# A change to a kernel

A Trainium2 kernel in Tile. Each change is traced through the code before it is run; then its result is given, and at the end why.

## The inputs

From the reference program:

~~~python
kernel_name = 'mk_gnn_ffn_d1_gnn_r16_7a6314'
~~~

The reference program's inputs, by name, type and shape:

~~~text
x: float32 [3125, 256]
src: int32 [103125]
dst: int32 [103125]
L0_gnn_W1: float32 [256, 256]
L0_gnn_b1: float32 [256]
L0_gnn_W2: float32 [256, 256]
L0_gnn_b2: float32 [256]
L0_gnn_prelu_a: float32 []
L0_ffn_gate_w: float32 [256, 8]
L0_ffn_gate_b: float32 [8]
L0_ffn_W1: float32 [8, 256, 512]
L0_ffn_b1: float32 [8, 512]
L0_ffn_W2: float32 [8, 512, 256]
L0_ffn_b2: float32 [8, 256]
~~~

## The kernel

This version passes the check below. Parts that the changes do not touch are left out, as marked.

~~~python
from contextlib import ExitStack
import concourse.bass as bass
import concourse.tile as tile
from concourse import mybir
from concourse.masks import make_identity
from concourse._compat import with_exitstack
F32 = mybir.dt.float32
FR = mybir.dt.float32r
BF = mybir.dt.bfloat16
F16 = mybir.dt.float16
I32 = mybir.dt.int32
AF = mybir.ActivationFunctionType
# ... lines 13 to 20 left out
NT = 25
# ... lines 22 to 54 left out
):
# ... lines 56 to 61 left out
    NT = -(-N // P)
# ... lines 63 to 75 left out
    keep = ctx.enter_context(tc.tile_pool(name="keep", bufs=1))
# ... lines 77 to 89 left out
    acc = keep.tile([P, NT, D + 1], F32, name="acc")
# ... lines 91 to 97 left out
    ps_a = scat.enter_context(tc.tile_pool(name="ps_a", bufs=2, space=bass.MemoryType.PSUM))
# ... lines 99 to 194 left out
    before = []
    for g in range(NG):
# ... lines 197 to 211 left out
        now = []
        for c in range(G):
# ... lines 214 to 220 left out
            for o in now:
# ... lines 222 to 228 left out
            now.append(d)
        before = now
# ... lines 231 to 235 left out
    with tc.tile_pool(name="ablk", bufs=2) as ap_, tc.tile_pool(name="cw_", bufs=2) as cwk, tc.tile_pool(
        name="at", bufs=4
    ) as atp, tc.tile_pool(name="ps_t", bufs=2, space=bass.MemoryType.PSUM) as ps_t, tc.tile_pool(
# ... lines 239 to 241 left out
    ) as ps_p:
        TG = 4
        groups = [list(range(a, min(a + TG, NT))) for a in range(0, NT, TG)]
        def conv(layer):
            wd = D + 1 if layer == 0 else D
            for h in range(NT):
# ... lines 248 to 256 left out
                def turned(g):
# ... lines 258 to 260 left out
                    at = atp.tile([P, TG, P], F32, name="at")
                    nc.scalar.copy(at[:, : len(g), :], pt[:, : len(g), :])
                    return at
                pe = ps_e.tile([P, D + 1], F32, name="pe")
                nxt = turned(groups[0])
                for i, g in enumerate(groups):
                    at = nxt
                    if i + 1 < len(groups):
                        nxt = turned(groups[i + 1])
                    for j, n in enumerate(g):
                        nc.tensor.matmul(
                            pe[:, :wd], at[:, j, :], xw[:, n, :wd], start=(n == 0), stop=(n == NT - 1)
# ... lines 273 to 279 left out
                for n in range(NT):
# ... lines 281 to 284 left out
                    if h == 0:
                        nc.vector.tensor_copy(acc[:, n, :wd], po[:, :wd])
                    else:
                        nc.vector.tensor_tensor(acc[:, n, :wd], po[:, :wd], acc[:, n, :wd], op=ALU.add)
        conv(0)
        nc.vector.tensor_scalar(inv_n, acc[:, :, D], 1.0, None, op0=ALU.max)
# ... lines 291 to 294 left out
        for t in range(NT):
            u = cwk.tile([P, D], F32, name="u")
            nc.vector.scalar_tensor_tensor(
                u, acc[:, t, :D], inv_n[:, t : t + 1], gb[0], op0=ALU.mult, op1=ALU.add
# ... lines 299 to 313 left out
    def prepare(ts):
# ... lines 315 to 317 left out
        for j, t in enumerate(ts):
# ... lines 319 to 321 left out
            nc.vector.scalar_tensor_tensor(
                u, acc[:, t, :D], inv_n[:, t : t + 1], gb[1], op0=ALU.mult, op1=ALU.add
# ... lines 324 to 327 left out
            nc.vector.tensor_tensor(acc[:, t, :D], xt, o, op=ALU.add)
            xf = wk.tile([P, D], F32, name="xf")
            layernorm(xf, acc[:, t, :D], wk)
# ... lines 331 to 359 left out
        for j, t in enumerate(ts):
# ... lines 361 to 366 left out
            nc.vector.tensor_tensor(acc[:, t, :D], pb, acc[:, t, :D], op=ALU.add)
        return xfT, cw
    def experts(ts, xfT, cw):
        n = len(ts)
        w = n * P
        for e in range(E):
# ... lines 373 to 382 left out
            for j, t in enumerate(ts):
                py = ps_y.tile([P, D], F32, name="py")
# ... lines 385 to 389 left out
                nc.vector.scalar_tensor_tensor(
                    acc[:, t, :D], py, cw[:, j, e : e + 1], acc[:, t, :D], op0=ALU.mult, op1=ALU.add
                )
        for t in ts:
            r = rows_of(t)
            nc.sync.dma_start(out[t * P : t * P + r, :], acc[0:r, t, :D])
    blocks = [list(range(a, min(a + TB, NT))) for a in range(0, NT, TB)]
    ready = prepare(blocks[0])
    for i, ts in enumerate(blocks):
        now = ready
        if i + 1 < len(blocks):
            ready = prepare(blocks[i + 1])
        experts(ts, *now)
# ... lines 403 to 407 left out
def _main(ctx, tc, nc, a, out, seen):
    def pool(name, bufs, side="left", **kw):
        return tc.tile_pool(name=name, bufs=bufs, side=side, **kw)
    def apart(now, before, why):
        for o in before:
            tc.declare_no_dep(now.ins, o.ins, reason=why)
        before.append(now)
# ... lines 415 to 517 left out
    def norm_b(c):
        xt = xts.pop(c)
# ... lines 520 to 634 left out
    def advance(k):
        while mms and k:
            if next(mms[0], 0) == 0:
                mms.pop(0)
            else:
                k -= 1
    for b in range(13):
# ... lines 642 to 659 left out
        build(b, k2s.pop(b), step)
# ... lines 661 to 706 left out
    def to_nodes(c, steps):
        c0, w = CH[c]
        acc = [ps_a.tile([P, 512], F32, name=f"acc{k}") for k in range(2)]
        pd = ps_p.tile([P, 512], F32, name="pd", tag="pp")
        for g in range(5):
            ab, ar = ready.pop(g) if c == 0 and g in ready else spread(c0, w, g)
# ... lines 713 to 715 left out
            for q in range(5):
                t = 5 * g + q
                m = P if t < 24 else NR
                for k in range(2):
                    for j in range(2):
                        nc.tensor.matmul(acc[k][:, 0:w], efH[0:m, t, j, k * P : k * P + P], ar[0:m, q, 0:w],
                                         start=(t == 0 and j == 0), stop=(t == NT - 1 and j == 1))
            nc.tensor.matmul(pd[:, 0:w], ones, dp[:, 0:w], start=(g == 0), stop=(g == 4))
            if steps:
                steps.pop(0)()
# ... lines 726 to 730 left out
        for k in range(2):
            gf = wk2.tile([P, 512], F32, name="gf")
            nc.vector.tensor_tensor(gf[:, 0:w], acc[k][:, 0:w], drow[:, 0:w], op=ALU.mult)
# ... lines 734 to 792 left out
    for b in range(13):
        k = 2 if b < 12 else 1
        c0, w = 256 * b, 128 * k
        acc = [ps_a.tile([P, 512], F32, name=f"acc{q}") for q in range(k)]
        for n0 in (0, 10, 20):
# ... lines 798 to 805 left out
            for q in range(k):
                m = P if k == 2 else NR
                for n in range(nn):
                    for j in range(2):
                        v = slice(0, D) if j == 0 else slice(D + 2, W)
                        nc.tensor.matmul(acc[q][0:m, 0:D], ar[:, n, q * P : q * P + m], xw2[:, n0 + n, v],
                                         start=(n0 + n + j == 0), stop=(n0 + n == NT - 1 and j == 1))
        for q in range(k):
            split_ef(2 * b + q, P if k == 2 else NR, acc[q][:, 0:D], None)
# ... lines 815 to 912 left out
    def store(early=False):
        while stores:
            o, i = stores.pop(0)
# ... lines 916 to 930 left out
    def finish1(b, accs):
        k, t, r = span(b)
        u = F[b][1][0:r, 0:k]
        for q in range(k):
            nc.vector.scalar_tensor_tensor(u[:, q], accs[q][0:r, 0:D], dinv[0:r, t + q : t + q + 1], u[:, q],
                                           op0=ALU.mult, op1=ALU.add)
            yield
        xf = gn.tile([P, 2, D], F32, name="xf", bufs=2)
        nc.scalar.activation(xf[0:r, 0:k], u, AF.Relu, scale=-1.0)
        F[b].append(xf)
    def finish2(b):
        k, t, r = span(b)
        xt, lb, xf = F[b]
        u, x2 = lb[0:r, 0:k], xt[0:r, 0:k]
        nc.vector.scalar_tensor_tensor(u, xf[0:r, 0:k], oma[0:r], u, op0=ALU.mult, op1=ALU.add)
        yield
        nc.vector.tensor_tensor(x2, u, x2, op=ALU.add)
        yield
        stores.append((rows_of(out, b), x2))
        st2 = gn.tile([P, 2, 6], F32, name="st2", bufs=2)
        mv2 = gn.tile([P, 2, 2], F32, name="mv2", bufs=2)
        for q in range(k):
            nc.vector.bn_stats(st2[0:r, q], x2[:, q])
            yield
        for q in range(k):
            nc.vector.bn_aggr(mv2[0:r, q], st2[0:r, q])
            yield
        F[b].append(mv2)
# ... lines 959 to 964 left out
    def finish3(b):
        k, t, r = span(b)
        xt, lb, xf, mv2, rs2 = F[b]
        nc.vector.reciprocal(rs2[0:r, 0:k], rs2[0:r, 0:k])
        yield
        for q in range(k):
            nc.vector.tensor_scalar(xf[0:r, q], xt[0:r, q], mv2[0:r, q, 0:1], rs2[0:r, q : q + 1],
                                    op0=ALU.subtract, op1=ALU.mult)
            yield
        stores.append((rows_of(lnd[:, 0:D], b), xf[0:r, 0:k]))
# ... lines 975 to 984 left out
    def finish4(b):
        k, t, r = span(b)
        xfT, pt = F[b]
        nc.vector.tensor_tensor(xfT[:, 1, 0:k, :, 0:r], pt[:, 0:k, :, 0:r], xfT[:, 0, 0:k, :, 0:r], op=ALU.subtract)
        yield
# ... lines 990 to 1000 left out
    def finish5(b):
        k, t, r = span(b)
        pg = F.pop(b)
        nc.vector.tensor_tensor(lgA[0:r, t : t + k], pg[0:r, 0:k], gateb[0:r, None].to_broadcast([r, k, E]), op=ALU.add)
        yield
# ... lines 1006 to 1075 left out
        pos = gw.tile([P, GT, 2], F32, name="pos")[:, 0:k]
        nc.vector.tensor_reduce(pos, mp, AX.X, ALU.add)
        yield 200
        si = gw.tile([P, GT, 2], I32, name="si")[:, 0:k]
        nc.vector.tensor_scalar(si, pos, 1.0 / P, -63.5 / P, op0=ALU.mult, op1=ALU.add)
        yield 100
        sf = sfA[:, i : i + k]
        nc.vector.tensor_copy(sf, si)
        yield 100
        nc.vector.scalar_tensor_tensor(p2A[:, i : i + k], sf[:, :, :, None].to_broadcast([P, k, 2, 2]), float(-P),
                                       pos[:, :, :, None].to_broadcast([P, k, 2, 2]), op0=ALU.mult, op1=ALU.add)
        yield 100
    sq2 = gc.tile([P, NT, 2, 2], F16, name="sq2")
    now = [0]
    def places(n, early):
        s0, s1 = (0, EARLY) if early else (EARLY, SLOTS)
        pc = ps_q.tile([P, E], F32, name="pc", tag="pp")
        nc.tensor.matmul(pc, oneb, base[-1][:, 0], start=True, stop=True)
        yield None
        f = gw.tile([P, 1, E], F32, name="f")
        fi = gw.tile([P, E], I32, name="fi")
        nc.vector.tensor_scalar(fi, pc, 1.0 / P, (-63.5 if early else 63.5) / P, op0=ALU.mult, op1=ALU.add)
        yield 80
        nc.vector.tensor_copy(f[:, 0], fi)
        yield 80
        if not early:
            nc.vector.tensor_tensor(f, f, used, op=ALU.subtract)
            yield 80
        le = gw.tile([P, E, E], F32, name="le")
        nc.vector.tensor_tensor(le, lo, f.to_broadcast([P, E, E]), op=ALU.mult)
        yield 130
        cend = gw.tile([P, 1, E], F32, name="cend")
        nc.vector.tensor_reduce(cend[:, 0, :], le, AX.X, ALU.add)
        yield 130
        S7, ns = E - 1, s1 - s0
        past = gw.tile([1, SLOTS - EARLY, S7], BF, name="past")[:, 0:ns]
        nc.vector.tensor_tensor(past, sl_f[:, 0:ns].to_broadcast([1, ns, S7]),
                                cend[0:1, :, 0:S7].to_broadcast([1, ns, S7]), op=ALU.is_ge)
        yield 7 * ns + 60
        se = gw.tile([1, SLOTS - EARLY], F32, name="se")[:, 0:ns]
        nc.vector.tensor_reduce(se, past, AX.X, ALU.add)
        yield 7 * ns + 60
        nc.vector.tensor_copy(tabs[:, s0:s1], se)
        nc.vector.tensor_tensor(cend, cend, f, op=ALU.subtract)
        yield 150
        if early:
            nc.vector.tensor_scalar(used, cend, -1.0, float(EARLY), op0=ALU.mult, op1=ALU.add)
            yield 80
            nc.vector.tensor_scalar(used, used, 0.0, None, op0=ALU.max)
            yield 80
            nc.vector.tensor_tensor(used, used, f, op=ALU.min)
            yield 80
        else:
            nc.vector.tensor_tensor(cend, cend, used, op=ALU.subtract)
            yield 80
        par = gw.tile([P, 2, E], BF, name="par")
        nc.vector.tensor_copy(par[:, 0], used[:, 0])
        nc.vector.tensor_copy(par[:, 1], cend[:, 0])
        yield 150
        ms = gw.tile([P, 2 * NT, 2], F32, name="ms")[:, 0 : 2 * n]
        for q0 in range(0, 2 * n, 26):
            k = min(26, 2 * n - q0)
            mp = big([k, 2, E], BF)
            mk = mkA[:, 0:n].rearrange("p t j e -> p (t j) e")[:, q0 : q0 + k, None]
            nc.vector.tensor_tensor(mp, mk.to_broadcast([P, k, 2, E]), par[:, None].to_broadcast([P, k, 2, E]),
                                    op=ALU.mult)
            yield 280
            nc.vector.tensor_reduce(ms[:, q0 : q0 + k], mp, AX.X, ALU.add)
            yield 480
        sf = sfA[:, 0:n].rearrange("p t j -> p (t j)")
        nc.vector.tensor_tensor(ms[:, :, 0], sf, ms[:, :, 0], op=ALU.is_ge if early else ALU.is_lt)
        yield 120
        nc.vector.scalar_tensor_tensor(ms[:, :, 0], ms[:, :, 0], 1000.0, sf, op0=ALU.mult, op1=ALU.add)
        yield 120
        nc.vector.tensor_tensor(sq2[:, 0:n].rearrange("p t j o -> p (t j) o"), ms[:, :, 0:1].to_broadcast([P, 2 * n, 2]),
                                ms[:, :, 1:2].to_broadcast([P, 2 * n, 2]), op=ALU.add)
        yield 150
        if early:
            pl = ps_t.tile([P, SLOTS], F32, name="pl", tag="pt4")
        else:
# ... lines 1156 to 1162 stand in the diff
                yield None
            sum_up()
            listing(m0, s0, s1, 2 * n)
            made.append((m0, now[0]))
            yield 750
        yield None
        sum_up()
        yield None
        listed(pl, s0, s1)
        yield 500
    CE = 5
    ohs = {}
    def listing(m0, s0, s1, last):
        m1 = min(m0 + CE, last)
        ns, m = s1 - s0, m1 - m0
        def pairs(ap, n):
            return ap.rearrange("p t j o -> p (t j) o")[:, m0:m1, None, :].to_broadcast([P, m, n // 2, 2])
        def io(n):
            return iof[:, 0:n].rearrange("p (a b) -> p a b", b=2)[:, None].to_broadcast([P, m, n // 2, 2])
        def split(ap):
            return ap.rearrange("p m (a b) -> p m a b", b=2)
        oP = big([CE, P], F16)[:, 0:m]
        nc.vector.tensor_tensor(split(oP), io(P), pairs(p2A, P), op=ALU.is_equal)
        oS = gw.tile([P, CE, SLOTS - EARLY], F16, name="oS", bufs=4)[:, 0:m, 0:ns]
        nc.vector.tensor_tensor(split(oS), io(ns), pairs(sq2, ns), op=ALU.is_equal)
        nc.vector.tensor_tensor(split(oS), split(oS), pairs(v2A, ns), op=ALU.mult)
        ohs[m0] = oP, oS, m, ns, last
    def listing_mm(m0, pl):
        oP, oS, m, ns, last = ohs.pop(m0)
        for q in range(m):
            nc.tensor.matmul(pl[:, 0:ns], oP[:, q], oS[:, q], start=(m0 + q == 0), stop=(m0 + q == last - 1))
    def listed(pl, s0, s1):
        ns = s1 - s0
        gt = gw.tile([P, SLOTS - EARLY], F32, name="lgt")[:, 0:ns]
        nc.vector.tensor_scalar(gt, pl[:, 0:ns], 0.0, None, op0=ALU.is_gt)
        eq = gw.tile([P, SLOTS - EARLY], F32, name="leq")[:, 0:ns]
        nc.vector.tensor_scalar(eq, pl[:, 0:ns], 0.0, None, op0=ALU.is_equal)
        nc.vector.scalar_tensor_tensor(gt, pl[:, 0:ns], float(MID), gt, op0=ALU.add, op1=ALU.subtract)
        nc.vector.tensor_copy(giA[:, s0:s1], gt)
        nc.vector.scalar_tensor_tensor(aiA[:, s0:s1], eq, float(N), gt, op0=ALU.mult, op1=ALU.add)
    def fetch_rows(s):
        xg = xg_pool.tile([P, D + E], F32, name="xg", bufs=XB)
        d = nc.gpsimd.indirect_dma_start(
            out=xg, out_offset=None, in_=lnd, in_offset=bass.IndirectOffsetOnAxis(ap=giA[:, s : s + 1], axis=0)
        )
        if s < EARLY:
            early_reads.append(d)
            for g in late_stores:
                tc.declare_no_dep(d.ins, g.ins, reason="the early tiles are of earlier tokens")
        rows[s] = xg
    rows, xTs, hbs, hTs = {}, {}, {}, {}
    parts = [(b, t0) for b in range(13) for t0 in (0, 9, 18)]
    abs_, ars = {}, {}
    def load(c):
        b, t0 = parts[c]
        tt = min(9, NT - t0)
        w = P * span(b)[0]
        ab = abp.tile([P, 2304], BF, name="ab2")[:, 0 : 9 * w].rearrange("p (n c) -> p n c", n=9)
        nc.sync.dma_start_transpose(ab[:, 0:tt, :], AT[256 * b : 256 * b + w, t0 * P : (t0 + tt) * P])
        abs_[c] = ab
    def convert(c):
        b, t0 = parts[c]
        tt = min(9, NT - t0)
        w = P * span(b)[0]
        ab = abs_.pop(c)
        ar = arp.tile([P, 2304], FR, name="ar2").rearrange("p (n c) -> p n c", n=9)
        h = tt if c >= 26 else (2 * tt + 1) // 3
        nc.scalar.copy(ar[:, 0:h, 0:w], ab[:, 0:h, :])
# ... lines 1231 to 1240 stand in the diff
                for j in range(2):
                    nc.tensor.matmul(acc[q][:, 0:D], ar[0:m, n, q * P : q * P + P], efH[0:m, t, j],
                                     start=(t + j == 0), stop=(t == NT - 1 and j == 1))
    ET = mybir.EngineType
    evs = {}
    def load_regs(s, n):
        _, v = nc.values_load_multi_w_load_instructions(
            tabs[0:1, s : s + n], engines=[ET.PE, ET.DVE], min_val=0, max_val=E - 1,
            skip_runtime_bounds_check_because="a count of at most E - 1 comparisons",
        )
        for q in range(n):
            evs[s + q] = v[q]
    def turn_x1(s):
        xg = rows[s]
        pt = ps_t.tile([P, 4, P], F32, name="pt4", tag="pt4")
        for j in range(2):
            nc.tensor.transpose(pt[:, j], xg[:, j * P : j * P + P], identf)
        xTs[s] = pt
    sched = ExitStack()
    sched.enter_context(tc.manual_schedule(engines={ET.PE, ET.DVE, ET.SP, ET.Activation}))
    for c in range(2):
        load(c)
    convert(0)
    load(2)
    convert(1)
    accs = {}
    BUD = (2700, 2700, 2700)
    early_done = []
    def work():
        for i, k, at in ((0, 8, 17), (8, 4, 23), (12, 4, 29)):
            yield "at", at
            yield from gates(i, k)
        yield from places(16, True)
        for s in range(0, EARLY, 8):
            load_regs(s, min(8, EARLY - s))
        for s in range(XB):
            fetch_rows(s)
        early_done.append(now[0]); print("EARLYDONE", now[0])
        yield "at", TX + 6
        yield from gates(16, 9)
        yield from places(NT, False)
    todo = work()
    wait = [0]
    left = [0]
    def pull(c, one=False):
        now[0] = c
        while c >= wait[0] and left[0] > 0:
            try:
                w = next(todo)
# ... lines 1290 to 1296 stand in the diff
                left[0] -= w + (0 if one else 80)
                if one:
                    break
        return True
    def mix(c, *gens):
        for g in gens:
            for _ in g:
                pull(c, True)
    TX = len(parts)
    for c, (b, t0) in enumerate(parts):
        u, j = divmod(c, 3)
        p1 = u - 1 if u >= 1 else None
        p2 = u - 2 if u >= 2 else None
        if j == 0:
            accs[b] = bank[2 * (u % 2) :][: span(b)[0]]
            before1(b)
        if c + 3 < len(parts):
            load(c + 3)
# ... lines 1315 to 1349 stand in the diff
            turn_x1(1)
    s2.close()
    efp.close()
    fp = ExitStack()
    fc = fp.enter_context(pool("fc", 1, "right", reuse_waits="tile"))
    fh = fp.enter_context(pool("fh", HB, "right", reuse_waits="tile"))
    fw = fp.enter_context(pool("fw", 2, "right", reuse_waits="tile"))
    W2 = fc.tile([P, E, 2, 4, D], FR, name="W2")
    b2c8 = fc.tile([P, E, D], F32, name="b2c8")
    def turn_x2(s):
        pt = xTs[s]
        xT = fw.tile([P, 2, 2, P], FR, name="xT")
        nc.scalar.copy(xT[:, 0], pt[:, 0:2])
        nc.vector.tensor_tensor(xT[:, 1], pt[:, 0:2], xT[:, 0], op=ALU.subtract)
        xTs[s] = xT
        nc.vector.tensor_copy(wcol[:, s : s + 1], rows.pop(s)[:, bass.ds(evs[s] + D, 1)])
        n = s + XB
        if n < (EARLY if s < EARLY else SLOTS):
            fetch_rows(n)
    def turn_x(s):
        turn_x1(s)
        turn_x2(s)
    def hidden(s, hb):
        e = evs[s]
        xT = xTs.pop(s)
        ph = bank[2 + s % 2]
        i = 0
        for k in range(2):
            for wj, xj in ((0, 0), (0, 1), (1, 0)):
                nc.tensor.matmul(ph, xT[:, xj, k], W1[:, bass.ds(e, 1), wj, k].rearrange("p a b -> p (a b)"),
                                 start=(i == 0), stop=(i == 5))
                i += 1
        nc.vector.tensor_tensor(hb, ph, b1c8[:, bass.ds(e, 1)].rearrange("p a b -> p (a b)"), op=ALU.add)
        hbs[s] = hb
    def gelu(s):
        nc.scalar.activation(hbs[s], hbs[s], AF.Gelu)
    def turn_h(s):
        hb = hbs.pop(s)
        pt = ps_t.tile([P, 4, P], F32, name="pt4", tag="pt4")
        for j in range(4):
            nc.tensor.transpose(pt[:, j], hb[:, j * P : j * P + P], identf)
        hT = fl.tile([P, 2, 4, P], FR, name="hT")
        nc.scalar.copy(hT[:, 0], pt)
        nc.vector.tensor_tensor(hT[:, 1], pt, hT[:, 0], op=ALU.subtract)
        hTs[s] = hT
    def result(s):
        hT = hTs.pop(s)
        e = evs.pop(s)
        py = bank[s % 2][:, 0:D]
        i = 0
        for k in range(4):
            for wj, xj in ((0, 0), (0, 1), (1, 0)):
                nc.tensor.matmul(py, hT[:, xj, k], W2[:, bass.ds(e, 1), wj, k].rearrange("p a b -> p (a b)"),
                                 start=(i == 0), stop=(i == 11))
                i += 1
        yo = fl.tile([P, D], F32, name="yo", bufs=3)
        nc.vector.tensor_tensor(yo, py, b2c8[:, bass.ds(e, 1)].rearrange("p a b -> p (a b)"), op=ALU.add)
        nc.scalar.activation(yo, yo, AF.Copy, scale=wcol[:, s : s + 1])
        nc.gpsimd.indirect_dma_start(
            out=out, out_offset=bass.IndirectOffsetOnAxis(ap=aiA[:, s : s + 1], axis=0), in_=yo, in_offset=None,
            compute_op=ALU.add, bounds_check=N - 1, oob_is_err=False,
        )
    turn_x2(0)
    turn_x2(1)
    mix(TX, finish1(12, accs.pop(12)))
    def early(s):
        hidden(s, fh.tile([P, H], F32, name="hb"))
        turn_x(s + 2)
        for e in (0, 1, 2) if s == 0 else (s + 2,):
            if e < E:
                load_w(W2, a["ffn_W2"], slice(e, e + 1), nc.sync)
        store()
        if s == E - 1:
            nc.sync.dma_start(b2c8, bcast(a["ffn_b2"], E * D).rearrange("p (e h) -> p e h", e=E))
    more = {
        0: lambda s: turn(11),
        1: lambda s: (mix(s, finish4(11)), mix(s, finish2(12))),
        2: lambda s: (logits(11), root(12), mix(s, finish5(11)), mix(s, finish3(12))),
        3: lambda s: turn(12),
        4: lambda s: mix(s, finish4(12)),
        5: lambda s: (logits(12), mix(s, finish5(12))),
    }
    for s in range(HB):
        early(s)
        left[0] = 500
        if s in more:
            more[s](TX + s)
        pull(TX + s)
# ... lines 1438 to 1451 left out
    def some(i):
        for _ in range(3):
            if late is None and not pull(TX + HB + i, True):
# ... lines 1455 to 1457 left out
    for i in range(0, SLOTS + 1):
        known = EARLY if late is None or i < late + 2 else SLOTS
        left[0] = BX
# ... lines 1461 to 1486 left out
        if late is not None and i == late + 1:
            while turned < max(EARLY, nxt + 2):
# ... lines 1489 to 1550 left out
~~~

## The check

Each version is built for the chip and then run in the instruction-level simulator with its race detector on. The run must end, and the outputs must be finite and agree with the reference within bounds. A version can fail by a data race, a semaphore race, a deadlock, NaN or inf, wrong values, a read of memory that it has not written, or a refusal by the build. The simulator fills memory that was never written with NaN and refuses most reads of bytes that still belong to an earlier tile. Tile gives a tile its slot at its first write; tiles of one tag take their slots in the order in which the code first writes them, while other ready work may be reordered; a deadlock over slots is found when the kernel is built. The race detector takes semaphore waits and drains, with what follows from them, as order. Queue order serves between TensorE's matmuls and transposes, except in the row-tile case below; on another engine it does not order a compute instruction's write after an earlier compute instruction's read, whatever the distance. It also counts as data races, when nothing orders them, two engines on one PSUM bank and 32-partition quadrant, reads included; two matmuls from different row tiles of one tiling mode into one bank and quadrant; and two Pool instructions in which different Q7 cores both read or both write the same 16 partitions, the cores being counted from each operand's start partition. A wait on an engine's compute instruction covers its earlier compute instructions. Most reads of SBUF or PSUM bytes last written under another tensor's name are refused, padding included.

## Change 1, to the kernel above

~~~diff
--- before.py
+++ after.py
@@ -1156,7 +1156,7 @@
             pl = ps_q.tile([P, SLOTS], F32, name="pl", tag="pp")
         made = []
         def sum_up():
-            while made and made[0][1] < now[0]:
+            while made and made[0][1] <= now[0] - 0.5:
                 listing_mm(made.pop(0)[0], pl)
         for m0 in range(0, 2 * n, CE):
             if len(made) == 4:
@@ -1231,10 +1231,12 @@
         if h < tt:
             nc.vector.tensor_copy(ar[:, h:tt, 0:w], ab[:, h:tt, :])
         ars[c] = ar
-    def products(c, acc):
+    def products(c, acc, between):
         b, t0 = parts[c]
         ar = ars.pop(c)
         for q in range(span(b)[0]):
+            if q:
+                between()
             for n in range(min(9, NT - t0)):
                 t = t0 + n
                 m = P if t < 24 else NR
@@ -1290,7 +1292,7 @@
             except StopIteration:
                 return False
             if w is None:
-                wait[0] = c + 1
+                wait[0] = c + 0.5
             elif type(w) is tuple:
                 wait[0] = max(wait[0], w[1])
             else:
@@ -1315,35 +1317,36 @@
         store(c <= 32)
         if c + 2 < len(parts):
             convert(c + 2)
-        products(c, accs[b])
-        left[0] = BUD[j] if c < 29 else 6000
+        left[0] = 1500
+        products(c, accs[b], lambda: pull(c))
+        left[0] = 2000 if c < 29 else 2500
         if j == 0:
             if p2 is not None:
                 turn(p2)
             if p1 is not None:
-                mix(c, finish1(p1, accs.pop(p1)))
+                mix(c + 0.5, finish1(p1, accs.pop(p1)))
             if u < 8:
                 load_w(W1, a["ffn_W1"], slice(u, u + 1), nc.scalar)
             if u == 8:
                 nc.scalar.dma_start(b1c8, bcast(a["ffn_b1"], E * H).rearrange("p (e h) -> p e h", e=E))
         if j == 1:
             if p2 is not None:
-                mix(c, finish4(p2))
+                mix(c + 0.5, finish4(p2))
                 logits(p2)
             if p1 is not None:
-                mix(c, finish2(p1))
+                mix(c + 0.5, finish2(p1))
         if j == 2:
             before2(b)
             if p1 is not None:
                 root(p1)
             if p2 is not None:
-                mix(c, finish5(p2))
+                mix(c + 0.5, finish5(p2))
             if 1 <= u < 9:
                 split_w(W1, u - 1, nc.gpsimd)
-            pull(c)
+            pull(c + 0.5)
             if p1 is not None:
-                mix(c, finish3(p1))
-        pull(c)
+                mix(c + 0.5, finish3(p1))
+        pull(c + 0.5)
         if c == 37:
             assert early_done, (c, early_done)
             turn_x1(0)
~~~

### Trace

1. Hunks in order.
- `sum_up`: the test on the creation time of a `made` entry becomes `<= now[0] - 0.5`. It decides when `listing_mm` is issued into `pl` (tag `pt4` early, tag `pp` late), and so how long `oP` and `oS` live.
- `products` takes `between` and calls it before `q == 1`. It lies between the matmuls into `acc[0]` and those into `acc[1]`.
- `pull`: after `yield None`, `wait[0] = c + 0.5`.
- Main loop: `left[0] = 1500`, then products with `pull(c)` inside, then `left[0]` of 2000 or 2500. All later `mix` and `pull` calls of the part use `c + 0.5`.

2. Half-step clock, `sum_up`. Can an entry be left in `made` when `listed` runs? An entry made at now = 30 is followed by `yield None` with wait = 30.5. The resume has now >= 30.5, and 30 <= 30.0 pops it. An entry made at 30.5 gets wait 31, and at 31 the test is 30.5 <= 30.5. All values are exact halves. The final `yield None; sum_up()` therefore empties the list.

3. The live count of `oP` and `oS`. `if len(made) == 4: yield None` then `sum_up()` stands before each `listing`. After the None, every entry is at least 0.5 old, so all four go. At most four `oS` are live against `bufs=4`. The bound is that of the old text. The slot count behind `big` is left out, but the number of live `oP` tiles does not rise.

4. The later phases. `pull(TX + s)` and `pull(TX + HB + i, True)` pass integers. With wait = c + 0.5 the next admitted call is c + 1, as with the old c + 1. On integers, `<= now - 0.5` and `< now` agree. `mix(s, ...)` in `more` is called with TX + s, so it sets `now[0]` to the same integer as the following `pull(TX + s)`. These places are unaffected.

5. Accumulation groups. `between` sits between q = 0 and q = 1. Part c = 15 (u = 5) uses `bank[2]` and `bank[3]`. The work generator writes only `pc` and `pl`, from `ps_q` and `ps_t`. Could its `start=True` clear bits of an open `acc` group? The Trainium skill's PSUM page limits the clear to the bank holding the output, crossed with the written quadrants. Two live tiles are in different banks. The groups of `acc` already stayed open over three parts with other matmuls in between. No harm there.

6. Part with span 1: b = 12, c = 36, 37, 38. `for q in range(1)` never calls `between`, so the 1500 is overwritten unused. Each of these parts has 2500. The assertion at c = 37 needs `early_done`. From c = 29 on the parts up to 35 give up to 4000 each and 36 and 37 give 2500 each, about 33000 in all, before the costs of `mix`, which the printed `pull` does not charge. `places(16, True)` costs 7 listings at 750 = 5250, two `mp` chunks at 760 = 1520, 500 at the end and about 2000 of small steps plus 80 per step. The parts of `gates` left out cannot be summed. Nothing printed suggests that the assertion trips.

7. `pt4` and `pp` slots. `turn(p2)` at j == 0 is read by `finish4(p2)` at j == 1. An early `pl` may lie beside it. No cycle shows in the printed lines. The slot counts of `ps_q` and `ps_t` are left out.

8. Now the moved start of the work. `work` begins with `for i, k, at in ((0, 8, 17), (8, 4, 23), (12, 4, 29))`, `yield "at", at`, `yield from gates(i, k)`. First trip: at c = 0, `between` calls `pull(0)`, `next(todo)` gives ("at", 17), and wait[0] = 17. Until c = 16 nothing more runs: 16.5 >= 17 is false.

9. What must be written before `gates(0, 8)`? It treats tiles 0 to 7. Their logits come from `finish5(b)`: `nc.vector.tensor_tensor(lgA[0:r, t : t + k], pg[0:r, 0:k], ...)`, with two tiles per block, as 13 blocks cover 25 tiles. Tiles 6 and 7 belong to b = 3. `finish5(p2)` runs at j == 2 with p2 = u - 2, that is at c = 3(b + 2) + 2 = 3b + 8. For b = 3 this is c = 17, exactly the `at` value. For `gates(8, 4)` the last block is b = 5, c = 23. For `gates(12, 4)` it is b = 7, c = 29. The three thresholds have no margin.

10. Old order at c = 17: `products` without any pull, `before2`, `root`, then `mix(c, finish5(3))`. The generator issues its `lgA` write before its first yield, and only that yield leads to `pull(17)`. So `gates(0, 8)` was issued after the write of `lgA[:, 6:8]`.

11. New order at c = 17: divmod(17, 3) = (5, 2), span(5) = 2. `left[0] = 1500`, `products(17, ...)`, q = 1, `between()` → `pull(17)`. The test `17 >= 17 and 1500 > 0` holds. `next(todo)` enters `gates(0, 8)` and its first VectorE instructions are issued. `mix(17.5, finish5(3))`, which writes `lgA[:, 6:8]`, comes afterwards. Does something reorder them? VectorE is in `manual_schedule`, and dependencies follow the order of the code, so the read stands ahead of the write and the write merely waits for it. Had the `at` entries been half a step higher, the case would close; they are untouched.

12. Is the first part of `gates` a reader of `lgA`? Lines 1006 to 1075 are left out, as is any initial fill of `lgA`. Its outputs (`p2A`, `sfA`, masks per expert) derive from the logits, and 1500 units allow several steps. The printed steps of it at 100 and 200 show that several run per pull. The only printed writer of `lgA[:, 6:8]` is `finish5(3)`. Without a fill, those columns hold bytes that `lgA` never wrote. With a fill of the whole tile, the result would be wrong but finite.

13. Late gates: `yield "at", TX + 6` = 45, while `finish5(12)` is issued in `more[5]` at s = 5. Pulls there are integral, so this order holds.

14. Weighing. The order fault of step 11 is certain on every schedule, as it is in the code order. It is met first at c = 17 and again at 23 and 29. The printed lines forecast a read of `lgA` columns before their first write. The second possibility is wrong values, if a hidden line fills `lgA` beforehand. No race is expected, since the dependency tracking orders the late write after the read.

Verdict before the run: it reads memory that it has not written, or goes out of bounds (chance of passing: 10 in 100).

### Result

The version read memory that it had not written, or went out of bounds.

~~~text
RuntimeError: Attempt to read data for sbuf tensor lgA_7488 (id: 618) accessed memory that's potentially conflicting with
  - gf_5818 (line 732, 
~~~

## Trying a fix

Steps 9 to 11 found it: the unwritten bytes of `lgA_7488`, last held by `gf_5818` (line 732), are likely its block 3 columns. The cut message gives no range. Each of 17, 23 and 29 must admit `gates` only after its own `finish5` write.

~~~diff
--- before.py
+++ after.py
@@ -1270,5 +1270,5 @@
     early_done = []
     def work():
-        for i, k, at in ((0, 8, 17), (8, 4, 23), (12, 4, 29)):
+        for i, k, at in ((0, 8, 17.5), (8, 4, 23.5), (12, 4, 29.5)):
             yield "at", at
             yield from gates(i, k)
~~~

`pull(17)` inside `products` now stops at 17.5. The first admitted call is the one after the `lgA` write of `finish5(3)`, as before the change; 23.5 and 29.5 do the same for blocks 5 and 7. The threshold 45 meets only integer calls. About 31500 units remain from 29.5 to the assertion at c = 37, likely enough. A cycle over the `pp` or `pt4` slots, whose counts are left out, is the main risk. Chance of passing: 77 in 100.

The patched version passed the check.

The pass confirms that waiting for the half step closes the refused read, and that the `early_done` assertion and the slots hold; the patched version was not run on a chip. It cures the fault. The three thresholds were not tested singly. The pull inside `products` can no longer start a `gates` group at 17, 23 or 29; the rest of the change stays. Which columns were unwritten remains a guess about left-out lines.

## Why change 1 failed

The rule comes from the check: most reads of SBUF or PSUM bytes last written under another tensor's name are refused. Dependencies follow the order of the code, so a consumer issued ahead of its producer gets no wait for it.

Before the change, these reads were protected by position: the first pull of c = 17 came from inside `mix(c, finish5(p2))`, after the generator had issued its write.

A chip would be harmed too: by the code order, the first steps of the gates would read stale bytes, and the result would be wrong.

The trace in hindsight. The forecast was right. Steps 9 to 11 decided it, and they hold. Step 12 rested on left-out lines for the gates' read of `lgA` and for a possible fill; the message settles that no fill protected the bytes read. Step 5 says that the work writes only `pc` and `pl` in PSUM; most of `gates` is left out, so the print does not show that. Step 6 guessed the small steps and could not sum `gates`; the pass of the patched version shows that the `early_done` assertion holds there. Steps 3 and 7 lacked the slot counts of `big`, `ps_q` and `ps_t`; the patched version passes with both places unchanged.

To carry over. When a change adds an earlier call that advances a generator of deferred work, recompute for each start threshold which producer is issued at that same loop count, and whether the new call comes before its write.
